# A change to a kernel

A Trainium2 kernel in raw Bass. Each change is traced through the code before it is run; then its result is given, and at the end why.

## The inputs

From the reference program:

~~~python
kernel_name = 'mk_seq_postln_d1_jaxref_r4_cb6094'
_drawn_inputs = setup_inputs
def setup_inputs(seed: int=0):
    np.random.seed(seed)
    _w = jnp.asarray
    def _L0_attn_setup():
        import jax, jax.numpy as jnp
        import numpy as np
        B, T, D = (4, 1024, 256)
        def _rmsnorm(y, w):
            return y * jax.lax.rsqrt(jnp.mean(y * y, axis=-1, keepdims=True) + 1e-06) * w
        key = jax.random.key(seed)
        ks = jax.random.split(key, 6)
        std = np.sqrt(2.0 / D).astype(np.float32)
        return {'x': jax.random.normal(ks[0], (B, T, D), dtype=jnp.float32), 'Wr': jax.random.normal(ks[1], (D, D), dtype=jnp.float32) * std, 'Wk': jax.random.normal(ks[2], (D, D), dtype=jnp.float32) * std, 'Wv': jax.random.normal(ks[3], (D, D), dtype=jnp.float32) * std, 'Wo': jax.random.normal(ks[4], (D, D), dtype=jnp.float32) * std, 'decay': jnp.ones((D,), dtype=jnp.float32) * 0.99, 'ln_w': jnp.ones((D,), dtype=jnp.float32)}
    _L0_attn_in = _L0_attn_setup()
    def _L0_ffn_setup():
        import jax, jax.numpy as jnp
        import numpy as np
        def _binarize(w):
            alpha = jax.lax.stop_gradient(jnp.mean(jnp.abs(w), axis=1, keepdims=True))
            bw = alpha * jnp.sign(w)
            return w + jax.lax.stop_gradient(bw - w)
        key = jax.random.key(seed)
        k1, k2, k3, k4, k5 = jax.random.split(key, 5)
        D, H = (256, 1024)
        x = jax.random.normal(k1, (64, 196, D), dtype=jnp.float32)
        w1 = jax.random.normal(k2, (H, D), dtype=jnp.float32) * 0.02
        b1 = jax.random.normal(k3, (H,), dtype=jnp.float32) * 0.02
        w2 = jax.random.normal(k4, (D, H), dtype=jnp.float32) * 0.02
        b2 = jax.random.normal(k5, (D,), dtype=jnp.float32) * 0.02
        return {'x': x, 'w1': w1, 'b1': b1, 'w2': w2, 'b2': b2}
    _L0_ffn_in = _L0_ffn_setup()
    _d = {'L0_attn_x': _L0_attn_in['x'], 'L0_attn_Wr': _L0_attn_in['Wr'], 'L0_attn_Wk': _L0_attn_in['Wk'], 'L0_attn_Wv': _L0_attn_in['Wv'], 'L0_attn_Wo': _L0_attn_in['Wo'], 'L0_attn_decay': _L0_attn_in['decay'], 'L0_attn_ln_w': _L0_attn_in['ln_w'], 'L0_ffn_w1': _L0_ffn_in['w1'], 'L0_ffn_b1': _L0_ffn_in['b1'], 'L0_ffn_w2': _L0_ffn_in['w2'], 'L0_ffn_b2': _L0_ffn_in['b2']}
    _x0 = _d['L0_attn_x']
    _d['L0_attn_x'] = jax.random.normal(jax.random.fold_in(jax.random.key(seed), 1), (8, 2048, 256), dtype=_x0.dtype)
    del _x0
    return _d
def setup_inputs(seed=0):
    import zlib
    import numpy as np
    out = dict(_drawn_inputs(seed))
    spreads = {'L0_attn_decay': (0.9900000095367432, 0.2), 'L0_attn_ln_w': (1.0, 0.2)}
    factors = {'L0_ffn_b1': 8.0, 'L0_ffn_b2': 2.923}
    for name, (base, spread) in spreads.items():
        noise = np.random.default_rng([zlib.crc32(name.encode()), seed]).standard_normal(out[name].shape)
        drawn = base * np.exp(spread * noise) if base else spread * noise
        out[name] = jnp.asarray(drawn.astype(out[name].dtype))
    for name, factor in factors.items():
        out[name] = (out[name] * factor).astype(out[name].dtype)
    return out
~~~

## The kernel

This version passes the check below. Parts that the changes do not touch are left out, as marked.

~~~python
import concourse.bass as bass
from concourse import mybir
from contextlib import ExitStack
P = 128
def postln_layer_kernel(nc, x, Wr, Wk, Wv, Wo, decay, ln_w, w1, b1, w2, b2, out):
    fp32, fp16, bf16 = mybir.dt.float32, mybir.dt.float16, mybir.dt.bfloat16
    ALU, ACT, AX = mybir.AluOpType, mybir.ActivationFunctionType, mybir.AxisListType
    B, T, D = x.shape
    H = w1.shape[0]
    CH = 512
    CPB = T // CH
    NCH = B * CPB
    TT = CH // P
    DC = D // P
    HC = H // P
    TOP = 16384.0
# ... lines 17 to 20 left out
    TINY = 1e-30
    EPS_RMS, EPS_LN = 1e-6, 1e-5
# ... lines 23 to 25 left out
    out_v = out.rearrange("b (c tt p) d -> (b c) p tt d", c=CPB, p=P)
    ctx = ExitStack()
    with ctx:
        def sb(name, shape, dt=fp32):
            return ctx.enter_context(nc.sbuf_tensor(name, shape, dt))
        def sem(name):
            return ctx.enter_context(nc.semaphore(name))
        ident = sb("ident", [P, P])
        ident16 = sb("ident16", [P, P], fp16)
        ones_col = sb("ones_col", [P, 1])
        ones_sq = sb("ones_sq", [P, P])
        ones_16 = sb("ones_16", [P, P], bf16)
        proj_hi = sb("proj_hi", [P, 3, DC, D], fp16)
        proj_lo = sb("proj_lo", [P, 3, DC, D], fp16)
        wo_hi = sb("wo_hi", [P, DC, D], fp16)
        wo_lo = sb("wo_lo", [P, DC, D], fp16)
        wo_inv = sb("wo_inv", [P, 1])
        w1T = sb("w1T", [P, DC, H], fp16)
# ... lines 44 to 50 stand in the diff
        w_inv = sb("w_inv", [P, 3])
        proj_in = sb("proj_in", [P, 3, DC, D])
        wo_in = sb("wo_in", [P, DC, D])
        w1_in = sb("w1_in", [P, HC, D])
# ... lines 55 to 64 left out
        alpha1 = sb("alpha1", [P, HC])
        alpha2 = sb("alpha2", [P, DC])
# ... lines 67 to 72 stand in the diff
        r_tanh = sb("r_tanh", [P, DC, CH])
        k_sb = sb("k_sb", [P, DC, CH])
        kvg = sb("kvg", [P, DC, CH])
        state = [sb(f"state{n}", [P, DC, CH]) for n in range(2)]
        y = sb("y", [P, DC, CH])
        y_hi = sb("y_hi", [P, DC, CH], fp16)
        y_lo = sb("y_lo", [P, DC, CH], fp16)
        bounds = sb("bounds", [P, DC + 1])
# ... lines 81 to 93 left out
        res = [sb(f"res{n}", [P, TT, D]) for n in range(CPB)]
        x1_st = sb("x1_st", [P, 2, TT, D], fp16)
        x1_t = sb("x1_t", [P, 2, TT, DC, P], fp16)
        x1_hi, x1_lo = x1_t[:, 0], x1_t[:, 1]
# ... lines 98 to 104 stand in the diff
        z_rstd = sb("z_rstd", [P, TT])
        z_neg = sb("z_neg", [P, TT])
        z_shift = sb("z_shift", [P, TT])
        warm = sb("warm", [P, 1])
# ... lines 109 to 114 stand in the diff
        ps_f = ctx.enter_context(nc.psum_tensor("ps_f", [P, 2, CH], fp32))
        ps_r = ctx.enter_context(nc.psum_tensor("ps_r", [P, 3, CH], fp32))
        ps_s = ctx.enter_context(nc.psum_tensor("ps_s", [P, CH], fp32))
        f1_bank = [ps_f[:, 0, :], ps_f[:, 1, :], ps_r[:, 2, :]]
# ... lines 119 to 130 stand in the diff
        s_small_in, s_decay_in = sem("small_in_s"), sem("decay_in_s")
        s_zeroed, s_ident, s_const = sem("zeroed_s"), sem("ident_s"), sem("const_s")
        s_wmax, s_wsum = sem("wmax_s"), sem("wsum_s")
        s_setup_pe, s_setup_ev, s_setup_v, s_setup_a = (sem(n) for n in ("setup_pe", "setup_ev", "setup_v", "setup_a"))
        s_sgn, s_sgn2, s_wcopy, s_ready = sem("sgn_s"), sem("sgn2_s"), sem("wcopy_s"), sem("weights_ready_s")
        s_winv, s_wscl, s_proj_hi, s_alpha = sem("winv_s"), sem("wscl_s"), sem("proj_hi_s"), sem("alpha_s")
        s_clip = sem("clip_s")
# ... lines 138 to 144 stand in the diff
        s_scan, s_y, s_ysq, s_ysqs = sem("scan_s"), sem("y_s"), sem("ysq_s"), sem("ysqs_s")
        s_yq, s_yq2, s_yscl, s_yinv, s_yinv2, s_yh, s_yl = (sem(n) for n in (
            "yq_s", "yq2_s", "yscl_s", "yinv_s", "yinv2_s", "yh_s", "yl_s"))
        s_bounds, s_xbounds = sem("bounds_s"), sem("xbounds_s")
        s_sums, s_root = sem("sums_s"), sem("root_s")
        s_o, s_ms, s_rms, s_u = sem("o_s"), sem("ms_s"), sem("rms_s"), sem("u_s")
        s_ust, s_umv, s_uve, s_urstd = sem("ust_s"), sem("umv_s"), sem("uve_s"), sem("urstd_s")
        s_x1, s_t1, s_x1h, s_x1l, s_x1t = sem("x1_s"), sem("t1_s"), sem("x1h_s"), sem("x1l_s"), sem("x1t_s")
# ... lines 153 to 159 stand in the diff
        def stand_alone(eng):
            eng.sem_inc(s_passed[eng is nc.vector], 1)
        def steps_of(eng, prologue, step):
            prologue()
            with eng.Fori(0, B - 1) as b:
# ... lines 165 to 168 left out
        def flat(t):
            return t.rearrange("p tt dc t -> p tt (dc t)")
        def banks(t):
            return t.rearrange("p a (b d) -> p (a b) d", d=D)
        def tile_groups(left):
            n = HC // 2 if left > 2 else 1
# ... lines 175 to 181 stand in the diff
            def load(c, b, j):
                sp.dma_start(x_in[j][:, :, :], x_v[c]).then_inc(s_x_in[j], 16)
            for n in range(CPB):
                sp.sem_inc(s_stored[n], 16)
            sp.sem_inc(s_zout, TT)
            sp.sem_inc(s_xt, 16)
            sp.sem_inc(s_x1t, 16)
# ... lines 189 to 197 left out
            def transpose(dst, src):
                return sp.dma_start(dst[:, :, :, :, :].rearrange("p s tt dc t -> p (s tt dc) t"),
                                    src[:, :, :, :].rearrange("p s tt d -> p (s tt d)"), transpose=True)
            def step(i, b, j, left):
# ... lines 202 to 204 left out
                if left > 2:
                    sp.wait_ge(s_x1l, i + 2)
                    sp.wait_ge(s_f1, HC * i + HC)
                    sp.sem_inc(s_issued, 1)
                    transpose(x1_t, x1_st).then_inc(s_x1t, 16)
                if left > 3:
                    sp.wait_ge(s_xl, i + 4)
# ... lines 212 to 222 stand in the diff
                for tt in range(TT):
                    for dc in range(DC):
                        last = nc.tensor.transpose(banks(dst)[:, tt, dc * P:(dc + 1) * P],
                                                   src[:, tt, dc * P:(dc + 1) * P], ident[:, :])
# ... lines 227 to 258 left out
            def O(c, k, last_chunk=False):
                dst = o_last if last_chunk else o_tok
                pe.wait_ge(s_ysqs, c + 1)
                for tt in range(TT):
                    last = nc.tensor.matmul(ps_s[:, tt:tt + 1], y_sqs[:, tt * P:(tt + 1) * P], ones_col[:, :],
                                            start=True, stop=True)
                last.then_inc(s_sums, 1)
# ... lines 266 to 272 stand in the diff
                    n = 0
                    for dc in range(DC):
                        for yy, w in ((y_hi, wo_hi), (y_hi, wo_lo), (y_lo, wo_hi)):
# ... lines 276 to 282 stand in the diff
                    pe.wait_ge(s_gelu, HC * c)
                transposes(ps_f[:, :, :], res[j], c).then_inc(s_t1, 1)
            def F1(c, left, tiles=range(HC), moved=False, gates=2):
                if moved:
                    pe.wait_ge(s_x1t, 16 * c + 16)
                pe.wait_ge(s_x1h, c + 1)
                pe.wait_ge(s_x1l, c + 1)
                for hc in tiles:
                    if hc == 0 and moved:
                        pe.wait_ge(s_gelu, HC * c)
                    if hc == NF - 1:
                        pe.wait_ge(s_r, DC * c + DC * min(left, gates))
                    if hc >= NF:
                        pe.wait_ge(s_gelu, HC * c + hc - NF + 1)
                    for dc in range(DC):
                        for n, xx in enumerate((x1_hi, x1_lo)):
                            last = nc.tensor.matmul(f1_bank[hc % NF], w1T[:, dc, hc * P:(hc + 1) * P],
                                                    xx[:, :, dc, :], start=(dc == 0 and n == 0),
# ... lines 301 to 307 stand in the diff
                pe.wait_ge(s_ysq, 2 * c + 2)
                if left > 3:
                    pe.wait_ge(s_xtmp, c + 2)
                nc.tensor.matmul(ps_bounds[:, 0:DC], ones_16[:, :], bounds_16[:, 0:DC], start=True,
                                 stop=True).then_inc(s_bounds, 1)
            def sum_wmax(dst, m, n, maxima):
# ... lines 314 to 343 stand in the diff
                    for ec in range(DC):
                        last = nc.tensor.transpose(proj_bank[n][:, dc * D + ec * P:dc * D + (ec + 1) * P],
                                                   proj_in[:, n, ec, dc * P:(dc + 1) * P], ident[:, :])
                last.then_inc(s_setup_pe, 1)
            def wo_transposes():
                pe.wait_ge(s_wo_in, 16)
                for dc in range(DC):
                    for ec in range(DC):
                        last = nc.tensor.transpose(ps_f[:, 1, dc * D + ec * P:dc * D + (ec + 1) * P],
# ... lines 353 to 374 left out
            def prologue():
# ... lines 376 to 413 left out
                sum_wmax(ps_wmax[:, 5:6], 5, 1, 6)
                F1(0, NCH, range(NF))
# ... lines 416 to 448 stand in the diff
                    F1(i + 1, left - 1, range(2, HC))
            steps_of(pe, prologue, step)
        @block.scalar
        def _(act):
            def xh(c, j, slot=0):
                act.wait_ge(s_tx, c + 1)
                act.wait_ge(s_xscl, c + 1)
                nc.scalar.activation(flat(x_split[slot][0]), banks(x_bank[slot][:, 0:DC, :]), ACT.Copy,
                                     scale=x_scl[:, j, 0:1]).then_inc(s_xh, 1)
# ... lines 458 to 476 left out
            def x1h_rows(c, j):
                act.wait_ge(s_x1, TT * c + TT)
                act.wait_ge(s_x1t, 16 * c)
                nc.scalar.activation(x1_st[:, 0], res[j][:, :, :], ACT.Copy, scale=X1S).then_inc(s_x1h, 1)
            def x1h(c, nth):
                act.wait_ge(s_t1, nth)
                nc.scalar.activation(flat(x1_hi), banks(ps_f[:, :, :]), ACT.Copy, scale=X1S).then_inc(s_x1h, 1)
            def gelu(c, tiles=range(HC)):
                for hc in tiles:
                    act.wait_ge(s_f1, HC * c + hc + 1)
# ... lines 487 to 500 stand in the diff
                act.wait_ge(s_gelu, HC * c + part.stop)
                nc.scalar.activation(hid_hi[:, part, :], hid[:, part, :], ACT.Copy,
                                     scale=hid_scale[:, :]).then_inc(s_hh, part.stop - part.start)
            act.dma_start(dec_c[:, 0, :], decay.rearrange("(c p) -> p c", p=P),
                          allow_slow_non_contiguous=True).then_inc(s_decay_in, 16)
            act.dma_start(lnw_c[:, :], ln_w.rearrange("(c p) -> p c", p=P),
# ... lines 507 to 516 stand in the diff
            for n in range(3):
                act.wait_ge(s_setup_pe, n + 1)
                act.wait_ge(s_wscl, n + 1)
                nc.scalar.activation(proj_hi[:, n].rearrange("p c e -> p (c e)"), proj_bank[n], ACT.Copy,
                                     scale=w_scl[:, n:n + 1]).then_inc(s_proj_hi, 1)
            def clip_table(n):
                cols = slice(n * CH, (n + 1) * CH)
# ... lines 524 to 535 left out
            def alphas1():
                act.wait_ge(s_w1_in, 16)
                for hc in range(HC):
                    nc.scalar.activation(abs_w1[:, hc, :], w1_in[:, hc, :], ACT.Abs,
                                         accum_out=alpha1[:, hc:hc + 1]).then_inc(s_alpha, 1)
            def alphas2():
                act.wait_ge(s_w2_in, 16)
                for dc in range(DC):
                    nc.scalar.activation(abs_w2[:, dc, :], w2_in[:, dc, :], ACT.Abs,
                                         accum_out=alpha2[:, dc:dc + 1]).then_inc(s_alpha, 1)
            def w1_copies():
# ... lines 547 to 552 stand in the diff
                    dst = w2T[:, half * 4:half * 4 + 4, :].rearrange("p a d -> p (a d)")
                    nc.scalar.activation(dst, ps_o[:, half, :].bitcast(fp16), ACT.Copy).then_inc(s_wcopy, 1)
            def prologue():
# ... lines 556 to 561 stand in the diff
                clip_table(1)
                r_gates(0, 0, (1,))
                signs(w1_in, w1_sgn, s_w1_in, s_sgn)
                ysq(0)
                r_gates(1, 1, (0,))
# ... lines 567 to 572 stand in the diff
                ysq(1)
                xh(2, 2)
                alphas2()
                clip_table(2)
                yh(1)
# ... lines 578 to 594 stand in the diff
                if left > 3:
# ... lines 596 to 602 stand in the diff
                    gelu(i + 1, range(0, 3))
# ... lines 604 to 609 stand in the diff
                    if left > 2:
# ... lines 611 to 613 left out
                    for part in tile_groups(left - 1):
                        if part.start > 3 or left == 2:
                            gelu(i + 1, range(part.start, part.stop))
# ... lines 617 to 630 stand in the diff
                                               scalar=x_scl[:, j, 0:1], in1=flat(x_split[slot][0]), op0=ALU.mult,
# ... lines 632 to 638 stand in the diff
                nc.vector.tensor_reduce(y_q[:, 0:1], ps_bounds[:, 0:DC], AX.X, ALU.add).then_inc(s_yq, 1)
                dve.wait_ge(s_yq, c + 1)
                nc.vector.tensor_scalar(y_q[:, 1:2], y_q[:, 0:1], 1.0 / YTOP ** 2, TINY, ALU.mult,
                                        ALU.max).then_inc(s_yq2, 1)
            def kvs(c, j, ec):
                dve.wait_ge(s_xun, c + 1)
# ... lines 645 to 668 left out
            def mean_sq(c):
                dve.wait_ge(s_sums, c + 1)
                nc.vector.tensor_scalar(ms[:, :], ps_s[:, 0:TT], 1.0 / D, 4.0 * EPS_RMS, ALU.mult,
# ... lines 672 to 679 stand in the diff
            def ustats(c):
                for tt in range(TT):
                    dve.wait_ge(s_u, TT * c + tt + 1)
                    nc.vector.bn_stats(u_st[:, tt, :], u[:, tt, :]).then_inc(s_ust, 1)
# ... lines 684 to 706 left out
            def hl(c, part, tail=None):
                if tail is None:
                    dve.wait_ge(s_hh, HC * c + (HC // 2 if part.stop <= HC // 2 else HC))
                elif part.start in POOL_TILES:
                    dve.wait_ge(s_hh_odd, len(POOL_TILES) * tail + POOL_TILES.index(part.start) + 1)
                else:
                    dve.wait_ge(s_hh, HC * (NCH - 2) + len(ACT_TILES) * tail + ACT_TILES.index(part.start) + 1)
# ... lines 714 to 728 stand in the diff
                    nc.vector.bn_aggr(z_mv[:, tt, :], z_st[:, tt, :]).then_inc(s_zmv, 1)
            chain = sem("dve_setup_chain")
# ... lines 731 to 735 left out
            def proj_scale(n):
                nc.vector.tensor_reduce(w_max[:, n:n + 1], proj_in[:, n], AX.XY, ALU.max,
                                        apply_absolute_value=True).then_inc(s_wmax, 1)
# ... lines 739 to 745 stand in the diff
            take_xbound(0, 0)
# ... lines 747 to 784 left out
            def hidden_bound():
# ... lines 786 to 790 left out
                nc.vector.tensor_scalar_mul(f1_scale[:, :], alpha1[:, :], 1.0 / (D * X1S)).then_inc(s_ready, 1)
            def hidden_scale():
                dve.wait_ge(s_wsum, 5)
                link(nc.vector.tensor_scalar_max(w_max[:, 5:6], ps_wmax[:, 5:6], TINY))
                link(nc.vector.reciprocal(w_scl[:, 5:6], w_max[:, 5:6]))
                nc.vector.tensor_scalar_mul(hid_scale[:, :], w_scl[:, 5:6], HTOP).then_inc(s_ready, 1)
# ... lines 797 to 803 stand in the diff
                kvs(0, 0, 0)
# ... lines 805 to 809 left out
                wo_split_lo()
# ... lines 811 to 817 stand in the diff
                mean_sq(0)
# ... lines 819 to 828 left out
                clip_min(3)
# ... lines 830 to 836 stand in the diff
                    residual1(i + 1, (j + 1) % CPB, o_tok if left > 2 else o_last)
                if left > 3:
                    take_xbound(i + 3, (j + 3) % CPB)
# ... lines 840 to 844 left out
                if left > 2:
                    kvs(i + 2, (j + 2) % CPB, 0)
# ... lines 847 to 856 stand in the diff
                elif left > 1:
                    for part in parts[2:5]:
                        hl(i, part, 0)
                    x1l(i + 1)
                    for part in parts[5:]:
# ... lines 862 to 875 stand in the diff
            steps_of(dve, prologue, step)
        @block.gpsimd
# ... lines 878 to 887 stand in the diff
            def y_unscale(c):
                nc.gpsimd.tensor_tensor(y_inv[:, 0:1], y_q[:, 1:2], half_one[:, :], ALU.pow).then_inc(s_yinv, 1)
                pool.wait_ge(s_yinv, c + 1)
                nc.gpsimd.tensor_tensor(y_inv[:, 1:2], y_inv[:, 0:1], wo_inv[:, :], ALU.mult).then_inc(s_yinv2, 1)
# ... lines 892 to 911 left out
            def root_z(c):
                pool.wait_ge(s_zmv, TT * c + TT)
                pool.wait_ge(s_zout, TT * c + TT)
                stand_alone(pool)
                nc.gpsimd.tensor_scalar(z_ve[:, :], z_mv[:, :, 1], EPS_LN, 1.0, ALU.add, ALU.mult).then_inc(s_zve, 1)
                pool.wait_ge(s_zve, c + 1)
                nc.gpsimd.tensor_tensor(z_rstd[:, :], z_ve[:, :], neg_half[:, :], ALU.pow).then_inc(s_zrstd, 1)
                nc.gpsimd.tensor_scalar(z_neg[:, :], z_mv[:, :, 0], -1.0, 1.0, ALU.mult, ALU.mult).then_inc(s_zneg, 1)
# ... lines 920 to 925 stand in the diff
            nc.gpsimd.memset(ones_sq[:, :], 1.0)
            nc.gpsimd.memset(ones_16[:, :], 1.0)
            nc.gpsimd.memset(neg_half[:, :], -0.5)
            nc.gpsimd.memset(neg_one[:, :], -1.0)
# ... lines 930 to 950 left out
            def prologue():
# ... lines 952 to 962 left out
                y_scale(1)
# ... lines 964 to 975 stand in the diff
                if left > 2:
                    ysqs(i + 2)
                if left > 2:
                    root_rms(i + 2)
# ... lines 980 to 986 stand in the diff
_OUTS = [((8, 2048, 256), 'float32')]
# ... lines 988 to 1005 left out
~~~

## The check

Each version is built for the chip and then run in the instruction-level simulator with its race detector on. The run must end, and the outputs must be finite and agree with the reference within bounds. A version can fail by a data race, a semaphore race, a deadlock, NaN or inf, wrong values, a read of memory that it has not written, or a refusal by the build. The simulator fills memory that was never written with NaN and refuses most reads of bytes that still belong to an earlier tile.

## Change 1, to the kernel above

~~~diff
--- before.py
+++ after.py
@@ -44,7 +44,10 @@
         w2T = sb("w2T", [P, HC, D], fp16)
         f1_scale = sb("f1_scale", [P, HC])
         b1c = sb("b1c", [P, HC])
-        b2c = sb("b2c", [P, DC])
+        b2_row = sb("b2_row", [P, TT, D])
+        alpha2_row = sb("alpha2_row", [P, TT // 2, D])
+        diag = sb("diag", [P, DC, P])
+        x_sq = sb("x_sq", [P, TT, D], bf16)
         hid_scale = sb("hid_scale", [P, 1])
         decay_f = sb("decay_f", [P, DC, CH])
         clip_g = sb("clip_g", [P, DC, T])
@@ -67,6 +70,7 @@
         hid_bound = sb("hid_bound", [P, 2, HC])
         x_in = [sb(f"x_in{n}", [P, TT, D]) for n in range(CPB)]
         x_scl = sb("x_scl", [P, CPB, 5])
+        x_root = sb("x_root", [P, 1])
         x_st = sb("x_st", [P, 2, TT, D], fp16)
         x_t = sb("x_t", [P, 2, TT, DC, P], fp16)
         x_hi, x_lo = x_t[:, 0], x_t[:, 1]
@@ -98,7 +102,6 @@
         hid = sb("hid", [P, HC, CH])
         hid_hi = sb("hid_hi", [P, HC, CH], fp16)
         hid_lo = sb("hid_lo", [P, HC, CH], fp16)
-        z_t = sb("z_t", [P, DC, CH])
         z_st = sb("z_st", [P, TT, 6])
         z_mv = sb("z_mv", [P, TT, 2])
         z_ve = sb("z_ve", [P, TT])
@@ -109,6 +112,7 @@
         neg_one = sb("neg_one", [P, 1])
         neg_half = sb("neg_half", [P, TT])
         half_one = sb("half_one", [P, 1])
+        z_t = w1_in[:, 0:TT, :]
         abs_w1 = hid[:, 0:HC // 2, :].rearrange("p a (b d) -> p (a b) d", d=D)
         abs_w2 = hid[:, HC // 2:HC, :].rearrange("p (c a) t -> p c (a t)", c=DC)
         ps_o = ctx.enter_context(nc.psum_tensor("ps_o", [P, 2, CH], fp32))
@@ -119,12 +123,14 @@
         NF = len(f1_bank)
         proj_bank = [ps_o[:, 0, :], ps_o[:, 1, :], ps_f[:, 0, :]]
         o_tok = ps_o[:, :, :].rearrange("p a (b d) -> p (a b) d", d=D)
+        z_bank = [t[:, n, 0:D] for t in (ps_o, ps_r) for n in range(2)]
         o_last = ps_r[:, 0:2, :].rearrange("p a (b d) -> p (a b) d", d=D)
         x_bank, x_split = [ps_r, ps_o], [(x_hi, x_lo), (x1_hi, x1_lo)]
         ps_bounds = ps_s[:, TT:TT + DC + 1]
         bounds_16 = bounds[:, :].bitcast(bf16)[:, 1::2]
         ps_wmax = ps_s[:, TT + DC + 1:TT + DC + 7]
         ps_womax = ps_f[:, 0, 0:2]
+        ps_arow = ps_s[:, CH - D:CH]
         w_max_16 = w_max[:, :].bitcast(bf16)[:, 1::2]
         s_proj_in = [sem(f"proj_in_s{n}") for n in range(3)]
         s_wo_in, s_w1_in, s_w2_in = (sem(n) for n in ("wo_in_s", "w1_in_s", "w2_in_s"))
@@ -138,7 +144,7 @@
         s_lnw, s_wo_hi = sem("lnw_s"), sem("wo_hi_s")
         s_passed = [sem("passed_pool_s"), sem("passed_dve_s")]
         s_x_in = [sem(f"x_in_s{n}") for n in range(CPB)]
-        s_xmax, s_xscl, s_xun = sem("xmax_s"), sem("xscl_s"), sem("xun_s")
+        s_xscl, s_xun = sem("xscl_s"), sem("xun_s")
         s_xtmp = sem("xtmp_s")
         s_tx, s_xh, s_xl, s_xt = sem("tx_s"), sem("xh_s"), sem("xl_s"), sem("xt_s")
         s_proj, s_r, s_kg, s_kvg = sem("proj_s"), sem("r_s"), sem("kg_s"), sem("kvg_s")
@@ -153,7 +159,9 @@
         s_hh_odd = sem("hh_odd_s")
         s_issued = sem("issued_s")
         s_f1, s_gelu, s_hh, s_hl = sem("f1_s"), sem("gelu_s"), sem("hh_s"), sem("hl_s")
-        s_f2, s_zt, s_t2, s_zadd = sem("f2_s"), sem("zt_s"), sem("t2_s"), sem("zadd_s")
+        s_f2, s_zmul, s_x1b, s_zadd = sem("f2_s"), sem("zmul_s"), sem("x1b_s"), sem("zadd_s")
+        s_diag, s_arow = sem("diag_s"), sem("arow_s")
+        s_xsq, s_xroot = sem("xsq_s"), sem("xroot_s")
         s_zst, s_zmv, s_zve, s_zrstd, s_zout = sem("zst_s"), sem("zmv_s"), sem("zve_s"), sem("zrstd_s"), sem("zout_s")
         s_zneg, s_zshift = sem("zneg_s"), sem("zshift_s")
         s_stored = [sem(f"stored_s{n}") for n in range(CPB)]
@@ -175,7 +183,7 @@
             return [slice(h, h + n) for h in range(0, HC, n)]
         POOL_TILES = [1, 3]
         ACT_TILES = [h for h in range(HC) if h not in POOL_TILES]
-        quarter = [slice(0, HC // 4), slice(HC // 4, HC // 2)]
+        pairs = [slice(h, h + 2) for h in range(0, HC, 2)]
         block = ctx.enter_context(nc.Block())
         @block.sync
         def _(sp):
@@ -212,11 +220,16 @@
                     sp.wait_ge(s_proj, 6 * i + 18)
                     sp.sem_inc(s_issued, 1)
                     transpose(x_t, x_st).then_inc(s_xt, 16)
-                sp.wait_ge(s_zout, TT * i + 2 * TT)
-                sp.dma_start(out_v[i], res[j][:, :, :]).then_inc(s_stored[j], 16)
+                if left > 1:
+                    sp.wait_ge(s_zout, TT * i + 2 * TT)
+                    sp.dma_start(out_v[i], res[j][:, :, :]).then_inc(s_stored[j], 16)
+                else:
+                    for half in (slice(0, 2), slice(2, TT)):
+                        sp.wait_ge(s_zout, TT * i + TT + half.stop)
+                        sp.dma_start(out_v[i][:, half], res[j][:, half, :]).then_inc(s_stored[j], 16)
             steps_of(sp, lambda: None, step)
             for n in range(CPB):
-                sp.wait_ge(s_stored[n], 16 + 16 * B)
+                sp.wait_ge(s_stored[n], 16 + 16 * B + (16 if n == CPB - 1 else 0))
         @block.tensor
         def _(pe):
             def transposes(dst, src, c):
@@ -266,7 +279,7 @@
                 pe.wait_ge(s_yh, c + 1)
                 pe.wait_ge(s_yl, c + 1)
                 if k >= 2 and not last_chunk:
-                    pe.wait_ge(s_zadd, c - 1)
+                    pe.wait_ge(s_zmul, 2 * c - 2)
                 elif k == 1:
                     pe.wait_ge(s_wcopy, 4)
                 for tt in range(TT):
@@ -276,7 +289,8 @@
                             last = nc.tensor.matmul(dst[:, tt, :], yy[:, dc, tt * P:(tt + 1) * P], w[:, dc, :],
                                                     start=(n == 0), stop=(n == 3 * DC - 1))
                             n += 1
-                last.then_inc(s_o, 1)
+                    if tt % 2:
+                        last.then_inc(s_o, 1)
             def T1(c, j, first):
                 pe.wait_ge(s_x1, TT * c + TT)
                 if not first:
@@ -301,7 +315,7 @@
                                                     stop=(dc == DC - 1 and n == 1))
                     last.then_inc(s_f1, 1)
             def sum_xbound(c):
-                pe.wait_ge(s_xmax, c + 1)
+                pe.wait_ge(s_xsq, c + 1)
                 nc.tensor.matmul(ps_bounds[:, DC:DC + 1], ones_16[:, :], bounds_16[:, DC:DC + 1], start=True,
                                  stop=True).then_inc(s_xbounds, 1)
             def sum_bounds(c, left):
@@ -314,30 +328,40 @@
                 pe.wait_ge(s_wmax, maxima)
                 nc.tensor.matmul(dst, ones_16[:, :], w_max_16[:, m:m + n], start=True,
                                  stop=True).then_inc(s_wsum, 1)
-            def F2(c, left, groups):
-                if groups[0].start == 0:
+            def F2(c, left, pieces):
+                if 0 in pieces[0][0] and pieces[0][1].start == 0:
                     if left > 2:
                         pe.wait_ge(s_u, TT * c + 2 * TT)
                     else:
-                        pe.wait_ge(s_zadd, c)
-                for tiles in groups:
-                    for dc in range(DC):
-                        for hc in tiles:
-                            if dc == 0:
-                                pe.wait_ge(s_hl, HC * c + hc + 1)
-                            for n, hh in enumerate((hid_hi, hid_lo)):
-                                last = nc.tensor.matmul(ps_o[:, dc, :], w2T[:, hc, dc * P:(dc + 1) * P],
-                                                        hh[:, hc, :], start=(hc == 0 and n == 0),
-                                                        stop=(hc == HC - 1 and n == 1))
+                        pe.wait_ge(s_zmul, 2 * c)
+                for tiles, hcs in pieces:
+                    for hc in hcs[::2]:
+                        if tiles[0] == 0:
+                            pe.wait_ge(s_hl, HC * c + hc + 2)
+                        for tt in tiles:
+                            for h in (hc, hc + 1):
+                                for n, hh in enumerate((hid_hi, hid_lo)):
+                                    last = nc.tensor.matmul(o_tok[:, tt, :], hh[:, h, tt * P:(tt + 1) * P],
+                                                            w2T[:, h, :], start=(h == 0 and n == 0),
+                                                            stop=(h == HC - 1 and n == 1))
+                    if tiles[-1] % 2:
+                        last.then_inc(s_f2, 1)
+            def F2_last(c):
+                pe.wait_ge(s_zmul, 2 * c)
+                for hc in range(HC):
+                    pe.wait_ge(s_hl, HC * c + hc + 1)
+                    for tt in range(TT):
+                        for n, hh in enumerate((hid_hi, hid_lo)):
+                            last = nc.tensor.matmul(z_bank[tt], hh[:, hc, tt * P:(tt + 1) * P], w2T[:, hc, :],
+                                                    start=(hc == 0 and n == 0), stop=(hc == HC - 1 and n == 1))
                         if hc == HC - 1:
                             last.then_inc(s_f2, 1)
-            def T2(c):
-                pe.wait_ge(s_zt, DC * c + DC)
-                for tt in range(TT):
-                    for dc in range(DC):
-                        last = nc.tensor.transpose(o_tok[:, tt, dc * P:(dc + 1) * P],
-                                                   z_t[:, dc, tt * P:(tt + 1) * P], ident[:, :])
-                last.then_inc(s_t2, 1)
+            def alpha2_to_row():
+                pe.wait_ge(s_diag, 1)
+                for dc in range(DC):
+                    last = nc.tensor.matmul(ps_arow[:, dc * P:(dc + 1) * P], ones_sq[:, :], diag[:, dc, :],
+                                            start=True, stop=True)
+                last.then_inc(s_arow, 1)
             def proj_transposes(n):
                 pe.wait_ge(s_proj_in[n], 16)
                 for dc in range(DC):
@@ -416,33 +440,34 @@
                 pe.wait_ge(s_ready, 2)
                 sum_xbound(3)
                 F1(0, NCH, range(NF, HC))
+                pe.wait_ge(s_xtmp, 4)
+                alpha2_to_row()
                 pe.wait_ge(s_gelu, 6)
                 R(2, False, looped=False, ecs=(0,), ms=(2,))
                 R(2, False, looped=False, ecs=(1,))
             def step(i, b, j, left):
-                if left > 2:
-                    F2(i, left, (range(0, HC // 2), range(HC // 2, HC)))
+                odd = [((1,), range(0, HC)), ((3,), range(0, HC))]
+                if left > 2:
+                    F2(i, left, [((0, 2), range(0, HC))] + odd)
+                elif left > 1:
+                    F2(i, left, [((0, 2), range(0, 2))])
+                    T1(i + 1, (j + 1) % CPB, False)
+                    F2(i, left, [((0, 2), range(2, HC))] + odd)
                 else:
-                    F2(i, left, (range(0, 1), range(1, 2)))
-                if left == 2:
-                    T1(i + 1, (j + 1) % CPB, False)
-                if left < 3:
-                    F2(i, left, [range(h, h + 2) for h in range(2, HC, 2)])
+                    F2_last(i)
                 if left > 1:
                     F1(i + 1, left - 1, range(0, 2), left > 2)
-                T2(i)
-                if left > 2:
+                if left > 2:
+                    F1(i + 1, left - 1, range(2, 3), True)
                     pe.wait_ge(s_ms, i + 2)
                     sum_bounds(i + 2, left)
-                    F1(i + 1, left - 1, range(2, 3), True)
                     mid = HC - 2 if left > 3 else HC // 2 + 1
                     F1(i + 1, left - 1, range(3, mid), True)
                     O(i + 2, 2, last_chunk=left == 3)
-                    F1(i + 1, left - 1, range(mid, HC - 1), True)
+                    F1(i + 1, left - 1, range(mid, HC), True)
                     if left > 4:
                         pe.wait_ge(s_ms, i + 3)
                         sum_xbound(i + 4)
-                    F1(i + 1, left - 1, range(HC - 1, HC), True)
                     if left > 3:
                         R(i + 3, False)
                 elif left > 1:
@@ -487,14 +512,17 @@
                     nc.scalar.activation(hid[:, hc, :], f1_bank[hc % NF], ACT.Gelu,
                                          bias=b1c[:, hc:hc + 1],
                                          scale=f1_scale[:, hc:hc + 1]).then_inc(s_gelu, 1)
-            def zt(c):
-                for dc in range(DC):
-                    act.wait_ge(s_f2, DC * c + dc + 1)
-                    nc.scalar.activation(z_t[:, dc, :], ps_o[:, dc, :], ACT.Identity, bias=b2c[:, dc:dc + 1],
-                                         scale=alpha2[:, dc:dc + 1]).then_inc(s_zt, 1)
-            def norm2(c, j):
+            def xsq(c, b, j, first=False):
+                act.wait_ge(s_x_in[j], 16 * b + 16)
+                if not first:
+                    act.wait_ge(s_xbounds, c)
+                nc.scalar.activation(x_sq[:, :, :], x_in[j][:, :, :], ACT.Square,
+                                     accum_out=bounds[:, DC:DC + 1]).then_inc(s_xsq, 1)
+            def norm2(c, j, last=False):
                 act.wait_ge(s_zshift, c + 1)
                 for tt in range(TT):
+                    if last and tt == 2:
+                        act.wait_ge(s_zshift, c + 2)
                     nc.scalar.activation(res[j][:, tt, :], res[j][:, tt, :], ACT.Identity,
                                          bias=z_shift[:, tt:tt + 1], scale=z_rstd[:, tt:tt + 1]).then_inc(s_zout, 1)
             def hh(c, part):
@@ -507,10 +535,11 @@
                           allow_slow_non_contiguous=True).then_inc(s_small_in, 16)
             act.dma_start(b1c[:, :], b1.rearrange("(c p) -> p c", p=P),
                           allow_slow_non_contiguous=True).then_inc(s_small_in, 16)
-            act.dma_start(b2c[:, :], b2.rearrange("(c p) -> p c", p=P),
-                          allow_slow_non_contiguous=True).then_inc(s_small_in, 16)
+            act.dma_start(b2_row[:, :, :], b2.rearrange("(o n d) -> o n d", o=1, n=1).to_broadcast(
+                [P, TT, D])).then_inc(s_small_in, 16)
             act.wait_ge(s_decay_in, 16)
             nc.scalar.activation(dec_c[:, 1, :], dec_c[:, 0, :], ACT.Sigmoid).then_inc(s_setup_a, 1)
+            xsq(0, 0, 0, first=True)
             act.wait_ge(s_setup_v, 1)
             nc.scalar.activation(dec_c[:, 2, :], dec_c[:, 1, :], ACT.Ln).then_inc(s_setup_a, 1)
             xh(0, 0)
@@ -547,6 +576,10 @@
                 act.wait_ge(s_setup_pe, 5)
                 for dc in range(DC):
                     nc.scalar.activation(w1T[:, dc, :], ps_f[:, dc, :].bitcast(fp16), ACT.Copy).then_inc(s_wcopy, 1)
+            def take_alpha2_row():
+                act.wait_ge(s_arow, 1)
+                for n in range(TT // 2):
+                    nc.scalar.activation(alpha2_row[:, n, :], ps_arow, ACT.Copy)
             def w2_copies():
                 act.wait_ge(s_setup_pe, 6)
                 for half in range(2):
@@ -556,6 +589,7 @@
                 act.wait_ge(s_setup_a, 2)
                 act.wait_ge(s_const, 1)
                 clip_table(0)
+                xsq(1, 0, 1)
                 r_gates(0, 0, (0,))
                 wo_split_hi()
                 xh(1, 1, slot=1)
@@ -567,6 +601,7 @@
                 yh(0)
                 w1_copies()
                 r_gates(1, 1, (1,))
+                xsq(2, 0, 2)
                 alphas1()
                 signs(w2_in, w2_sgn, s_w2_in, s_sgn2)
                 act.wait_ge(s_ysqs, 1)
@@ -578,17 +613,18 @@
                 clip_table(3)
                 w2_copies()
                 x1h(0, 1)
+                xsq(3, 0, 3)
                 nc.scalar.activation(warm[:, :], ones_col[:, :], ACT.Gelu)
                 act.wait_ge(s_ready, 1)
                 gelu(0)
+                take_alpha2_row()
                 act.wait_ge(s_ready, 2)
                 hh(0, tile_groups(NCH)[0])
-                act.wait_ge(s_alpha, HC + DC + 1)
             def step(i, b, j, left):
                 if left > 2:
                     r_gates(i + 2, (j + 2) % CPB, (0,))
+                    hh(i, tile_groups(left)[1])
                     x1h_rows(i + 1, (j + 1) % CPB)
-                    hh(i, tile_groups(left)[1])
                     r_gates(i + 2, (j + 2) % CPB, (1,))
                 elif left > 1:
                     x1h(i + 1, 2)
@@ -596,7 +632,6 @@
                     xh_rows(i + 3, (j + 3) % CPB)
                 if left > 2:
                     ysq(i + 2, (0,))
-                zt(i)
                 if left > 2:
                     ysq(i + 2, (1,))
                 if left > 3:
@@ -604,6 +639,8 @@
                     yh(i + 2)
                     gelu(i + 1, range(3, HC - 2))
                     hh(i + 1, tile_groups(left - 1)[0])
+                    if left > 4:
+                        xsq(i + 4, b + 1, j)
                     gelu(i + 1, range(HC - 2, HC))
                     norm2(i, j)
                 elif left > 1:
@@ -617,14 +654,10 @@
                         if part.start in ACT_TILES:
                             hh(i + 1, part)
                 if left < 4:
-                    norm2(i, j)
+                    norm2(i, j, left == 1)
             steps_of(act, prologue, step)
         @block.vector
         def _(dve):
-            def xmax(c, b, j):
-                dve.wait_ge(s_x_in[j], 16 * b + 16)
-                nc.vector.tensor_reduce(bounds[:, DC:DC + 1], x_in[j][:, :, :], AX.XY, ALU.max,
-                                        apply_absolute_value=True).then_inc(s_xmax, 1)
             def xl(c, j, slot=0):
                 dve.wait_ge(s_xh, c + 1)
                 nc.vector.scalar_tensor_tensor(out=flat(x_split[slot][1]), in0=banks(x_bank[slot][:, 0:DC, :]),
@@ -632,7 +665,7 @@
                                                op1=ALU.subtract).then_inc(s_xl, 1)
             def take_xbound(c, j):
                 dve.wait_ge(s_xbounds, c + 1)
-                nc.vector.tensor_scalar(x_scl[:, j, 1:2], ps_bounds[:, DC:DC + 1], TINY, 1.0 / TOP, ALU.max,
+                nc.vector.tensor_scalar(x_scl[:, j, 1:2], ps_bounds[:, DC:DC + 1], TINY, 1.0 / TOP ** 2, ALU.max,
                                         ALU.mult).then_inc(s_xtmp, 1)
             def take_bounds(c):
                 dve.wait_ge(s_bounds, c + 1)
@@ -672,8 +705,9 @@
                                         ALU.add).then_inc(s_ms, 1)
             def residual1(c, j, src=o_tok):
                 dve.wait_ge(s_rms, c + 1)
-                dve.wait_ge(s_o, c + 1)
                 for tt in range(TT):
+                    if tt % 2 == 0:
+                        dve.wait_ge(s_o, 2 * c + tt // 2 + 1)
                     nc.vector.scalar_tensor_tensor(out=u[:, tt, :], in0=src[:, tt, :], scalar=rms[:, tt:tt + 1],
                                                    in1=x_in[j][:, tt, :], op0=ALU.mult,
                                                    op1=ALU.add).then_inc(s_u, 1)
@@ -714,15 +748,38 @@
                 nc.vector.scalar_tensor_tensor(out=hid_lo[:, part, :], in0=hid[:, part, :], scalar=hid_scale[:, :],
                                                in1=hid_hi[:, part, :], op0=ALU.mult,
                                                op1=ALU.subtract).then_inc(s_hl, part.stop - part.start)
+            def zmul(c):
+                for half in range(2):
+                    dve.wait_ge(s_f2, 2 * c + half + 1)
+                    nc.vector.tensor_tensor(z_t[:, 2 * half:2 * half + 2, :], o_tok[:, 2 * half:2 * half + 2, :],
+                                            alpha2_row[:, :, :], ALU.mult).then_inc(s_zmul, 1)
             def zadd(c, j):
-                dve.wait_ge(s_t2, c + 1)
-                nc.vector.tensor_tensor(res[j][:, :, :], o_tok[:, :, :], res[j][:, :, :], ALU.add).then_inc(s_zadd, 1)
-            def zstats(c, j, between=None):
+                dve.wait_ge(s_zmul, 2 * c + 2)
+                dve.wait_ge(s_x1b, 16 * c + 16)
+                nc.vector.tensor_tensor(res[j][:, :, :], z_t[:, :, :], res[j][:, :, :], ALU.add).then_inc(s_zadd, 1)
+            def diagonal():
+                dve.wait_ge(s_alpha, HC + DC + 1)
+                for dc in range(DC):
+                    last = nc.vector.tensor_scalar(diag[:, dc, :], ident[:, :], alpha2[:, dc:dc + 1], None, ALU.mult)
+                last.then_inc(s_diag, 1)
+            def z_last(c, j):
+                dve.wait_ge(s_x1b, 16 * c + 16)
+                for tt in range(TT):
+                    dve.wait_ge(s_f2, 2 * c + tt + 1)
+                    nc.vector.tensor_tensor(z_t[:, tt, :], z_bank[tt], alpha2_row[:, 0, :], ALU.mult).then_inc(s_zmul, 1)
+                    dve.wait_ge(s_zmul, 2 * c + tt + 1)
+                    nc.vector.tensor_tensor(res[j][:, tt, :], z_t[:, tt, :], res[j][:, tt, :], ALU.add).then_inc(s_zadd, 1)
+                    dve.wait_ge(s_zadd, c + tt + 1)
+                    nc.vector.bn_stats(z_st[:, tt, :], res[j][:, tt, :]).then_inc(s_zst, 1)
+                    if tt % 2:
+                        dve.wait_ge(s_zst, TT * c + tt + 1)
+                        stand_alone(dve)
+                        for t in (tt - 1, tt):
+                            nc.vector.bn_aggr(z_mv[:, t, :], z_st[:, t, :]).then_inc(s_zmv, 1)
+            def zstats(c, j):
                 dve.wait_ge(s_zadd, c + 1)
                 for tt in range(TT):
                     nc.vector.bn_stats(z_st[:, tt, :], res[j][:, tt, :]).then_inc(s_zst, 1)
-                if between is not None:
-                    mean_sq(between)
                 dve.wait_ge(s_zst, TT * c + TT)
                 stand_alone(dve)
                 for tt in range(TT):
@@ -739,7 +796,6 @@
                 dve.wait_ge(s_wsum, n + 1)
                 link(nc.vector.tensor_scalar(w_inv[:, n:n + 1], ps_wmax[:, n:n + 1], TINY, 1.0 / TOP, ALU.max, ALU.mult))
                 nc.vector.reciprocal(w_scl[:, n:n + 1], w_inv[:, n:n + 1]).then_inc(s_wscl, 1)
-            xmax(0, 0, 0)
             dve.wait_ge(s_decay_in, 16)
             dve.wait_ge(s_setup_a, 1)
             nc.vector.tensor_scalar_max(dec_c[:, 1, :], dec_c[:, 1, :], CLIP_DEC).then_inc(s_setup_v, 1)
@@ -797,7 +853,6 @@
                 nc.vector.tensor_scalar(alpha2[:, :], alpha2[:, :], w_max[:, 5:6], 1.0 / (H * HTOP), ALU.mult,
                                         ALU.mult).then_inc(s_alpha, 1)
             def prologue():
-                xmax(1, 0, 1)
                 wo_maxima()
                 take_xbound(1, 1)
                 dve.wait_ge(s_clip, DC)
@@ -811,7 +866,6 @@
                 take_bounds(0)
                 dve.wait_ge(s_clip, 2 * DC)
                 kvs(1, 1, 0)
-                xmax(2, 0, 2)
                 yl(0)
                 scans(1, 1, 0)
                 kvs(1, 1, 1)
@@ -830,7 +884,7 @@
                 x1l(0)
                 mean_sq(1)
                 hidden_scale()
-                xmax(3, 0, 3)
+                diagonal()
             def step(i, b, j, left):
                 parts = tile_groups(left)
                 if left > 1:
@@ -847,10 +901,9 @@
                 if left > 1:
                     norm1(i + 1, b + (j + 1) // CPB, (j + 1) % CPB)
                 if left > 2:
-                    for part in quarter:
+                    for part in pairs:
                         hl(i, part)
                     x1l_rows(i + 1, (j + 1) % CPB)
-                    hl(i, parts[1])
                     scans(i + 2, (j + 2) % CPB, 0)
                     kvs(i + 2, (j + 2) % CPB, 1)
                     scans(i + 2, (j + 2) % CPB, 1)
@@ -862,14 +915,17 @@
                         hl(i, part, 0)
                 if left > 3:
                     xl_rows(i + 3, (j + 3) % CPB)
+                if left > 1:
+                    zmul(i)
                 if left > 2:
                     take_bounds(i + 2)
-                zadd(i, j)
-                if left > 2:
                     yl(i + 2)
-                zstats(i, j, i + 2 if left > 2 else None)
-                if left > 4:
-                    xmax(i + 4, b + 1, j)
+                    mean_sq(i + 2)
+                if left > 1:
+                    zadd(i, j)
+                    zstats(i, j)
+                else:
+                    z_last(i, j)
                 if left == 2:
                     for part in tile_groups(left - 1):
                         hl(i + 1, part, 1)
@@ -878,10 +934,21 @@
         def _(pool):
             def scales(c, j):
                 pool.wait_ge(s_xtmp, c + 1)
-                nc.gpsimd.tensor_tensor(x_scl[:, j, 0:1], x_scl[:, j, 1:2], neg_one[:, :], ALU.pow).then_inc(s_xscl, 1)
+                nc.gpsimd.tensor_tensor(x_scl[:, j, 0:1], x_scl[:, j, 1:2], neg_half[:, 0:1], ALU.pow).then_inc(s_xscl, 1)
             def unscales(c, j):
+                pool.wait_ge(s_xscl, c + 1)
+                nc.gpsimd.tensor_tensor(x_root[:, :], x_scl[:, j, 0:1], x_scl[:, j, 1:2], ALU.mult).then_inc(s_xroot, 1)
+                pool.wait_ge(s_xroot, c + 1)
                 nc.gpsimd.tensor_tensor(x_scl[:, j, 2:5], w_inv[:, :],
-                                        x_scl[:, j, 1:2].to_broadcast([P, 3]), ALU.mult).then_inc(s_xun, 1)
+                                        x_root[:, :].to_broadcast([P, 3]), ALU.mult).then_inc(s_xun, 1)
+            def x1b(c, j, moved, first=False):
+                if moved:
+                    pool.wait_ge(s_x1t, 16 * c + 16)
+                if not first:
+                    pool.wait_ge(s_x1b, 16 * c)
+                pool.wait_ge(s_x1l, c + 1)
+                pool.sem_inc(s_issued, 1)
+                pool.dma_start(res[j][:, :, :], b2_row[:, :, :], accum_op=ALU.add).then_inc(s_x1b, 16)
             def y_scale(c):
                 pool.wait_ge(s_yq2, c + 1)
                 nc.gpsimd.tensor_tensor(y_scl[:, :], y_q[:, 1:2], neg_half[:, 0:1], ALU.pow).then_inc(s_yscl, 1)
@@ -920,6 +987,21 @@
                 pool.wait_ge(s_zrstd, c + 1)
                 pool.wait_ge(s_zneg, c + 1)
                 nc.gpsimd.tensor_tensor(z_shift[:, :], z_neg[:, :], z_rstd[:, :], ALU.mult).then_inc(s_zshift, 1)
+            def root_z_half(c, half):
+                cols = slice(2 * half, 2 * half + 2)
+                pool.wait_ge(s_zmv, TT * c + 2 * half + 2)
+                pool.wait_ge(s_zout, TT * c + TT)
+                stand_alone(pool)
+                nc.gpsimd.tensor_scalar(z_ve[:, cols], z_mv[:, cols, 1], EPS_LN, 1.0, ALU.add,
+                                        ALU.mult).then_inc(s_zve, 1)
+                pool.wait_ge(s_zve, c + half + 1)
+                nc.gpsimd.tensor_tensor(z_rstd[:, cols], z_ve[:, cols], neg_half[:, cols], ALU.pow).then_inc(s_zrstd, 1)
+                nc.gpsimd.tensor_scalar(z_neg[:, cols], z_mv[:, cols, 0], -1.0, 1.0, ALU.mult,
+                                        ALU.mult).then_inc(s_zneg, 1)
+                pool.wait_ge(s_zrstd, c + half + 1)
+                pool.wait_ge(s_zneg, c + half + 1)
+                nc.gpsimd.tensor_tensor(z_shift[:, cols], z_neg[:, cols], z_rstd[:, cols],
+                                        ALU.mult).then_inc(s_zshift, 1)
             nc.gpsimd.memset(ident[:, :], 0.0).then_inc(s_zeroed, 1)
             nc.gpsimd.memset(ident16[:, :], 0.0).then_inc(s_zeroed, 1)
             nc.gpsimd.memset(ones_col[:, :], 1.0)
@@ -964,12 +1046,14 @@
                 y_unscale(1)
                 ysqs(1)
                 root_rms(1)
+                x1b(0, 0, False, True)
             def step(i, b, j, left):
                 if left > 3:
                     scales(i + 3, (j + 3) % CPB)
                     unscales(i + 3, (j + 3) % CPB)
                 if left > 1:
                     root_u(i + 1)
+                    x1b(i + 1, (j + 1) % CPB, left > 2)
                 if left > 2:
                     y_scale(i + 2)
                     y_unscale(i + 2)
@@ -980,7 +1064,11 @@
                 if left in (2, 3):
                     for h in POOL_TILES:
                         hh_odd(i + 1, slice(h, h + 1))
-                root_z(i)
+                if left > 1:
+                    root_z(i)
+                else:
+                    for half in range(2):
+                        root_z_half(i, half)
             steps_of(pool, prologue, step)
 _INS = ['L0_attn_x', 'L0_attn_Wr', 'L0_attn_Wk', 'L0_attn_Wv', 'L0_attn_Wo', 'L0_attn_decay', 'L0_attn_ln_w',
         'L0_ffn_w1', 'L0_ffn_b1', 'L0_ffn_w2', 'L0_ffn_b2']
~~~

### Trace

1. Hunks in order.
- Allocations: `b2_row`, `alpha2_row`, `diag`, `x_sq`, `x_root` are added. `z_t` becomes an alias of `w1_in[:, 0:TT, :]`.
- PSUM: `z_bank` is four half banks in ps_o and ps_r; `ps_arow` is columns 256..511 of ps_s.
- Semaphores: s_zmul, s_x1b, s_diag, s_arow, s_xsq and s_xroot come in; s_xmax, s_zt and s_t2 go.
- SP: the last chunk is stored as two halves on `s_stored[3]`.
- PE: O increments s_o twice. F2 produces token-major output. F2_last and alpha2_to_row are added, T2 is removed, and the step is reordered.
- ACT: xsq is added, zt is removed, norm2 is split for the last chunk, take_alpha2_row is added.
- DVE: xmax is removed; zmul, a new zadd, diagonal and z_last are added; mean_sq moves earlier.
- Pool: the scales use powers, x1b is an accumulating DMA, root_z_half is added.

2. F2 accumulation. Tiles 0 and 1 share bank 0 of ps_o, tiles 2 and 3 bank 1. Tiles (0, 2) interleave across different banks. Tile 1 starts after tile 0 has finished, so its bit clearing harms nothing. s_f2 rises after (1,) and after (3,), 2 per chunk. zmul(0) waits for 1, then 2. It reads bank 0 while PE writes tile 3 in bank 1, so the banks differ.

3. O and F2 reuse of ps_o. O(c) waits `2 * c - 2`; zmul(c-2) brings s_zmul to 2(c-2)+2, the same number. F2(c) waits `s_u >= TT * c + 2 * TT`, that is residual1(c+1). residual1 waits s_o 2c+1 and 2c+2, and O adds two. The counts agree.

4. F2_last. With NCH = 32 and c = 31 it waits s_zmul 62, reached by zmul(30). That follows residual1(31), the reader of o_last, on DVE. The four tiles lie in four banks, and z_last waits 63..66. DVE reads one bank while PE writes another.

5. alpha2 row. Is `diag` right? Column q of ones.T @ diag is `alpha2[q, dc]`, the row wanted. PE waits s_xtmp 4, set by take_xbound(3) in DVE step 0. On the printed lines that needs residual1(1), whose O(1) belongs to the PE prologue, partly left out. take_alpha2_row increments nothing, but hh(0, ...) follows it on ACT, and hl, F2 and zmul(0) follow s_hh. ScalarE is strict FIFO, which orders the read.

6. ps_s bank. ACT reads `ps_arow`; the next PE write is sum_bounds(2), behind s_ysq 6, which ACT raises later. DVE has finished take_xbound(3) and next reads at take_bounds(2).

7. x scale. v = sum of squares / TOP², scl = v^-0.5 and x_root = scl·v = v^0.5. A chunk has 131072 elements, root about 362, so scaled values reach about 226. That is safe for the fp16 high and low parts. x_root waits s_xroot c+1 before its read.

8. xsq and the prologue. `bounds[:, DC:DC+1]` is rewritten after s_xbounds c. Where PE calls sum_xbound(1) and (2) is left out, so a cycle with w1_copies cannot be decided there. In the loop xsq(i+4) precedes gelu tiles 6 and 7, while F1 tile 7 needs only gelu 5; PE then reaches sum_xbound.

9. x1b. It adds b2 to res after s_x1l c+1. x1l_rows has read res by then; for chunks 0 and 31, T1 precedes x1l. zadd waits s_x1b 16c+16. For c >= 1 each DMA waits for the previous one's full count. b2_row shares s_small_in with ln_w and b1; its waiters are left out, but a wait for ln_w has to take the full 48. s_issued has no printed waiter.

10. `z_t` over w1_in: its readers (signs, alphas1) finish before the first F1 result is scaled. zmul(c+1) follows zadd(c) on DVE.

11. What did zt(c) also order? Its s_f2 wait kept hh(c+1) from overwriting hid_hi under F2(c). Now gelu(c+1) waits s_f1, produced on PE after F2(c), and hh follows gelu. That role is still filled.

12. zt(c) also followed norm2(c-1) on ACT, which waits s_zshift c. So the old zt, T2, zadd, bn_aggr chain put the write of z_mv(c) after Pool's reads of z_mv(c-1) in root_z. Does another chain remain? For c <= 30, DVE's norm1(c+1) comes before zstats(c). It depends on Pool's root_u(c+1), issued after root_z(c-1). Those trips are ordered.

13. The last trip, c = 31, has no norm1(32). z_last has these waits:
- s_x1b 16·31+16: Pool issues x1b(31) in step 30, before root_z(30).
- s_f2: F2_last waits s_zmul 62 and s_hl. hl(31) is fed by ACT's hh(31) and Pool's hh_odd(31). On ACT `norm2(i, j, left == 1)` stands after the hh calls; on Pool hh_odd stands before `root_z(i)`.
- s_zmul, s_zadd, s_zst: DVE's own.

None implies that root_z(30) has read z_mv.

14. The two accesses: Pool in root_z(30) reads `z_mv[:, :, 1]` and `z_mv[:, :, 0]`; DVE in z_last(31) executes `nc.vector.bn_aggr(z_mv[:, t, :], z_st[:, t, :])`. stand_alone only increments s_passed. Could s_zout help? root_z_half waits on it, but that is Pool, after the fact; DVE does not wait. The few left-out lines of DVE's step sit among residual1, kvs and norm1 work that a last chunk does not do. In time Pool probably reads first, since DVE has eight hl tiles between, but only duration holds this.

15. root_z_half: counts c+half+1 = 32, 33 for s_zve and s_zshift, and norm2 waits 32 then 33. The halves use disjoint columns. The final s_stored[3] wait includes the extra 16.

16. Weighing: arithmetic, PSUM banks and counts hold. The order lost with zt is the z_mv rewrite in the last chunk against Pool's reads for chunk 30, so a data race report is the forecast. Left-out lines leave some room for a pass; a prologue cycle is the lesser risk.

Verdict before the run: it fails with a data race (chance of passing: 36 in 100).

### Result

The version failed with a data race.

~~~text
RaceCondition: Single-core race (core 0)
WRITE(z_mv) without proper synchronization with prior op READ(z_mv) which is Pool instruction #532, but this WRITE is only synchronized with Pool instructions through #531.
Prior Instruction I-4239 :  PL TensorScalarPtr out=[dt.float32@z_ve_set:[[4, 128], [1, 4]]] in=[dt.float32@z_mv_set+1:[[8, 128], [2, 4]], 0.00001, 1] op0=AluOpType.add reverse0=False op1=AluOpType.mult reverse1=False apply_transpose=False is_tensor_scalar_addr=False is_scalar_tensor_tensor=False is_tensor_tensor_scan=False negate_second_output=False  update:S[zve_s]++1
Current Instruction I-3822 : DVE BNStatsAggregate out=[dt.float32@z_mv_set:[[8, 128], [1, 2]]] in=[dt.float32@z_st_set:[[24, 128], [1, 6]]]  update:S[zmv_s]++1
~~~

## Trying a fix

Steps 12 to 14 found this: Pool instruction #532, I-4239, is root_z(30)'s read feeding `z_ve`; I-3822 is a `bn_aggr` in z_last(31), covered only through #531. DVE must await both z_mv readers; `s_zneg` at `c` covers both, since z_neg is issued after the s_zve wait.

~~~diff
--- before.py
+++ after.py
@@ -765,4 +765,5 @@
             def z_last(c, j):
                 dve.wait_ge(s_x1b, 16 * c + 16)
+                dve.wait_ge(s_zneg, c)
                 for tt in range(TT):
                     dve.wait_ge(s_f2, 2 * c + tt + 1)
~~~

root_z(30) raises s_zneg to 31 after both reads, so the new wait orders every rewrite of z_mv in z_last(31). root_z(30) needs zstats(30) and norm2(29), neither of which needs z_last(31), so no cycle appears. root_z_half raises s_zneg only after bn_aggr, hence after the wait. The remaining risk is a fault behind this one in the split tail, or wrong values from the new scales; their counts and columns check out. Chance of passing: 87 in 100.

The patched version passed the check.

The passing run confirms that the z_mv rewrite in `z_last(31)` is now ordered after both reads in `root_z(30)`; the patched version was not run on a chip. The patch cures the fault and keeps the whole change. Its wait heads `z_last`, so the first tiles' multiply, add and `bn_stats`, which do not touch `z_mv`, also wait for the two reads in `root_z(30)`. A wait directly before the first `bn_aggr` would order the rewrite as well, though that place was not run.

## Why change 1 failed

The deciding rule, from the Trainium skill's page "Trainium Architecture — The Big Picture", is that engines are ordered only by semaphores, and unsynchronised access to the same memory is a real hazard. Before the change, ACT ran `norm2(30)`, behind Pool's z_shift, and then `zt(31)`; T2, `zadd` and `bn_aggr` followed from it.

On a chip the hazard is exposed, though the eight `hl` tiles may give Pool time; not run there.

The trace in hindsight. Steps 12 to 14 decided it, and they hold: the order carried by `zt`, the missing `norm1(32)`, and Pool's earlier issue of what `z_last(31)` waits on. The counts that the last trip needs hold on a recount: `F2_last` waits `s_zmul` 62, `z_last` waits `s_f2` 63 to 66, and `norm2` waits 32, then 33.

The patched version's pass settles in the simulator the doubt of step 8 about a prologue cycle, and those of steps 5 and 9 about the left-out O(1) and the waiters of `s_small_in`. Step 12 rested on the left-out body of `norm1`, and step 14 on left-out DVE lines.

To carry over. When a change removes a stage that an engine ran after another wait, list every cross-engine order that passed through it, and test each on every kind of trip, the last one included, where the next chunk's work may no longer supply a substitute.
